# A change to a kernel

A Trainium2 kernel in raw Bass. Each change is traced through the code before it is run; then its result is given, and at the end why.

## The inputs

From the reference program:

~~~python
kernel_name = 'mk_vit_tower_d2_tok_img1024_r4_daf3ff'
~~~

The reference program's inputs, by name, type and shape:

~~~text
x: float32 [32, 3, 96, 96]
L0_tok_ln1_g: float32 [768]
L0_tok_ln1_b: float32 [768]
L0_tok_W_proj: float32 [768, 256]
L0_tok_b_proj: float32 [256]
L0_tok_ln2_g: float32 [256]
L0_tok_ln2_b: float32 [256]
L0_tok_cls_token: float32 [1, 1, 256]
L0_tok_pos_emb: float32 [1, 37, 256]
L0_attn_W_qkv: float32 [1536, 256]
L0_attn_W_proj: float32 [256, 512]
L0_attn_lambda_q1: float32 [16]
L0_attn_lambda_q2: float32 [16]
L0_attn_lambda_k1: float32 [16]
L0_attn_lambda_k2: float32 [16]
L0_ffn_w_gate: float32 [768, 256]
L0_ffn_w_up: float32 [768, 256]
L0_ffn_w_down: float32 [256, 768]
L1_attn_Wq: float32 [256, 256]
L1_attn_Wk: float32 [256, 256]
L1_attn_Wv: float32 [256, 256]
L1_attn_g_scale: float32 []
L1_ffn_Wq: float32 [256, 256]
L1_ffn_routers: float32 [255, 256]
L1_ffn_leaf_keys: float32 [256, 256]
L1_ffn_leaf_values: float32 [256, 256]
L1_ffn_Wout_w: float32 [256, 256]
L1_ffn_Wout_b: float32 [256]
~~~

## The kernel

This version passes the check below. Parts that the changes do not touch are left out, as marked.

~~~python
from contextlib import ExitStack
import math
import numpy as np
import concourse.bass as bass
from concourse import mybir
F32 = mybir.dt.float32
I16 = mybir.dt.int16
U16 = mybir.dt.uint16
ALU = mybir.AluOpType
ACT = mybir.ActivationFunctionType
AX = mybir.AxisListType
P = 128
IMGS = 32
PATCH = 36
TOK = PATCH + 1
NT = IMGS * TOK
CH = 4
CI = IMGS // CH
CT = CI * TOK
CP = CI * PATCH
PAIRS = CI // 2
ED = 256
ET = ED // P
PD = 768
PT6 = PD // P
HEADS = 16
# ... lines 27 to 30 left out
GAP = 64
PW = GAP + TOK
# ... lines 33 to 37 left out
C_ID, C_BD, C_MASK, C_COS, C_SIN, C_END = 0, 128, 256, 264, 301, 338
V_G1, V_B1, V_BP, V_G2, V_B2, V_CLS, V_WB, V_POS, V_END = 0, 6, 12, 14, 16, 18, 20, 22, 22 + 2 * TOK
def bc(ap, shape):
    return ap.to_broadcast(shape)
# ... lines 42 to 44 left out
        def sb(name, shape, dt=F32):
            return top.enter_context(nc.sbuf_tensor(name, shape, dt))
        K = {}
        K["h"] = sb("h", [P, ET, NT])
        K["xn"] = sb("xn", [P, ET, NT])
# ... lines 50 to 54 left out
        K["w1qk"] = sb("w1qk_sb", [P, ET, 2 * ED])
# ... lines 56 to 60 left out
        K["mask1"] = sb("mask1", [P, HT])
# ... lines 62 to 65 left out
        K["pr"] = sb("pr", [P, 4 * HT * GAP])
        K["vx"] = sb("vx", [P, CI, 2, HT * 32])
# ... lines 68 to 80 left out
def tokenizer(nc, K, xT, wtok, vecs, lams, gsc, cst, wqkT, wvT, wprojT, w_up, w_gate, w_down, w1qkT, w1vT):
    h, cs, vec, ident = K["h"], K["cst"], K["vec"], K["ident"]
    with ExitStack() as st:
        def sb(name, shape, dt=F32):
            return st.enter_context(nc.sbuf_tensor(name, shape, dt))
        def ps(name, shape):
            return st.enter_context(nc.psum_tensor(name, shape, F32))
        def sem(name):
            return st.enter_context(nc.semaphore(name))
# ... lines 90 to 95 left out
        sq = sb("t_sq", [P, PT6, CP])
# ... lines 97 to 108 left out
        raw = sb("raw_w", [P, 3, IT * ED])
# ... lines 110 to 135 left out
        sq_ready = sem("sq_ready")
# ... lines 137 to 216 left out
                def project(c):
                    pe.wait_ge(xc_ready, c + 1)
                    if c >= 2:
                        pe.wait_ge(zr_ready, c - 1)
                    for t in range(ET):
                        for k in range(PT6):
                            last = nc.tensor.matmul(p_z[:, c % 2, t, 0:CP], wg[:, k, t * P:(t + 1) * P],
                                                    xc[:, c % 2, k, :], start=(k == 0), stop=(k == PT6 - 1))
                    last.then_inc(z_ready, 1)
# ... lines 226 to 296 left out
                def square(c):
                    act.wait_ge(xc_ready, c + 1)
                    if c >= 1:
                        act.wait_ge(qs_half, c)
                    nc.scalar.activation(sq[:], xc[:, c % 2], ACT.Square).then_inc(sq_ready, 1)
# ... lines 302 to 431 left out
                nc.vector.tensor_scalar(K["mask1"][:], cs[:, C_MASK:C_MASK + HT], K["neglam"][:, 1:2], None, ALU.mult)
# ... lines 433 to 462 left out
def layernorm(nc, K, name, nth):
    h, xn = K["h"], K["xn"]
    with ExitStack() as st:
        def sb(n, shape, dt=F32):
            return st.enter_context(nc.sbuf_tensor(f"{name}_{n}", shape, dt))
        xc = sb("xc", [P, CH, ET, CT])
        sq = sb("sq", [P, CH, ET, CT])
# ... lines 470 to 511 left out
def diff_attention(nc, K):
    h, xn, cs, ident = K["h"], K["xn"], K["cst"], K["ident"]
    NU = ET * PAIRS
    BW = HT * TOK
    with ExitStack() as st:
        def sb(n, shape, dt=F32):
            return st.enter_context(nc.sbuf_tensor(f"da_{n}", shape, dt))
        def ps(n, shape):
            return st.enter_context(nc.psum_tensor(f"da_{n}", shape, F32))
        def sem(n):
            return st.enter_context(nc.semaphore(f"da_{n}"))
        xg, vx = K["xg"], K["vx"]
        pr = K["pr"][:].rearrange("p (s a b) -> p s a b", s=4, b=GAP)
# ... lines 525 to 528 left out
        kx = sb("kx", [P, ET, 2, CI, HT, TOK])
        vt = sb("vt", [P, PAIRS, 512])
        ex = sb("ex", [P, 4, 2 * HT, TOK])
        pts = sb("pts", [P, 2, 4 * PW])
        ot = sb("ot", [P, 4, CT])
        mx = sb("mx", [P, 2, 2 * HT])
        sm = sb("sm", [P, 2, 2 * HT])
        rc = sb("rc", [P, 4, 2 * HT])
        p_s = ps("p_s", [P, 2, 2, 512])
        p_t = ps("p_t", [P, 512])
        p_o = ps("p_o", [P, 512])
        p_v = ps("p_v", [P, 2, 512])
        xg_ready = sem("xg_ready")
        qk_ready = sem("qk_ready")
        rot_ready = sem("rot_ready")
        rot_used = sem("rot_used")
        kx_dve = sem("kx_dve")
        kx_act = sem("kx_act")
        v_ready = sem("v_ready")
        vt_ready = sem("vt_ready")
        vx_ready = sem("vx_ready")
        s_ready = sem("s_ready")
        max_ready = sem("max_ready")
        sub_ready = sem("sub_ready")
        exp_ready = sem("exp_ready")
        sum_ready = sem("sum_ready")
        inv_ready = sem("inv_ready")
        rc_ready = sem("rc_ready")
        norm_ready = sem("norm_ready")
        p_ready = sem("p_ready")
        pt_ready = sem("pt_ready")
        pts_ready = sem("pts_ready")
        pv_ready = sem("pv_ready")
        ot_ready = sem("ot_ready")
        y_ready = sem("y_ready")
        h_done = sem("h_done")
        JOBS = [("k", 0), ("q", 0), ("k", 1), ("q", 1)]
        def span(c):
            return bass.ds(c * CT, CT)
        with nc.Block() as block:
            @block.gpsimd
            def _(pool):
# ... lines 571 to 581 left out
                def units(c, first=False):
                    for u in range(NU):
                        e = ex[0:PW, u % 4]
                        pool.wait_ge(rc_ready, c * NU + u + 1)
                        nc.gpsimd.tensor_tensor(e, e, bc(rc[0:PW, u % 4].unsqueeze(2), [PW, 2 * HT, TOK]),
                                                ALU.mult).then_inc(norm_ready, 1)
                        pool.wait_ge(norm_ready, c * NU + u + 1)
                        if not first or u >= 4:
                            pool.wait_ge(pt_ready, c * NU + u - 4 + 1 + 1)
                        nc.gpsimd.tensor_tensor(pr[0:PW, u % 4, :, 0:TOK], e[:, 0:HT], e[:, HT:2 * HT],
                                                ALU.add).then_inc(p_ready, 1)
# ... lines 593 to 610 left out
            def _(pe):
                def job(c, j, first=False):
# ... lines 613 to 624 left out
                def values(c, p, first=False):
                    if p == 0:
                        pe.wait_ge(xg_ready, c + 1)
                        if not first:
                            pe.wait_ge(h_done, c)
                    if p >= 2:
                        pe.wait_ge(vt_ready, c * PAIRS + p - 1)
                    for k in range(ET):
                        both = xg[:, k, 2 * p:2 * p + 2, :].rearrange("p a b -> p (a b)")
                        last = nc.tensor.matmul(p_v[0:PW, p % 2, :], both[:, 0:PW], K["wv"][:, k, :],
                                                start=(k == 0), stop=(k == ET - 1))
                    last.then_inc(v_ready, 1)
                def scores(c, u):
# ... lines 638 to 646 left out
                    for m in range(2):
                        img = 2 * p + m
# ... lines 649 to 654 left out
                def turn(c, u):
                    pe.wait_ge(p_ready, c * NU + u + 1 + 1)
                    pe.wait_ge(pts_ready, c * NU + u + 1)
                    for hp in range(4):
                        src = pr[0:PW, u % 4, 2 * hp:2 * hp + 2, :].rearrange("p a b -> p (a b)")
                        last = nc.tensor.transpose(p_t[0:PW, hp * PW:(hp + 1) * PW], src[:, 0:PW], ident[0:PW, 0:PW])
                    last.then_inc(pt_ready, 1)
                def attend(c, u):
# ... lines 663 to 677 left out
                def project(c, t, more=True):
                    if t == 0:
                        pe.wait_ge(ot_ready, c * NU + NU + 1)
                        if more:
                            pe.wait_ge(vt_ready, (c + 2) * PAIRS)
                    for k in range(4):
                        last = nc.tensor.matmul(p_v[:, t, 0:CT], K["wp"][:, k, t * P:(t + 1) * P],
                                                ot[:, k, :], start=(k == 0), stop=(k == 3))
                    if t == ET - 1:
                        last.then_inc(y_ready, 1)
                def steps(c, lo, hi, first=False, more=True):
# ... lines 689 to 713 left out
            def _(act):
                def gather(c):
                    nc.scalar.copy(xg[:, :, :, 0:TOK],
                                   xn[:, :, span(c)].rearrange("p t (a b) -> p t a b", b=TOK)).then_inc(xg_ready, 1)
                def expand(c, t, heads):
                    act.wait_ge(rot_used, c * 8 + 4 * t + 2 + 1)
                    for hh in heads:
                        for half in range(2):
                            last = nc.scalar.activation(
                                kx[:, t, half, :, hh, :], kr[:, t, half].rearrange("p (a b) -> p a b", b=TOK),
                                ACT.Copy, scale=K["mask0"][:, hh:hh + 1])
                        last.then_inc(kx_act, 1)
                def values(c, p):
                    if p == 0:
                        act.wait_ge(vx_ready, c * (PAIRS * 4 * 16) + 1)
                    act.wait_ge(v_ready, c * PAIRS + p + 1)
                    nc.scalar.copy(vt[0:PW, p, :], p_v[0:PW, p % 2, :]).then_inc(vt_ready, 1)
                def steps(c, lo, hi, more=True):
# ... lines 732 to 765 left out
            def _(dve):
# ... lines 767 to 777 left out
                def expand(c, t, heads):
                    dve.wait_ge(rot_used, c * 8 + 4 * t + 2 + 1)
                    for hh in heads:
                        for half in range(2):
                            last = nc.vector.tensor_scalar(
                                kx[:, t, half, :, hh, :], kr[:, t, half].rearrange("p (a b) -> p a b", b=TOK),
                                K["mask0"][:, hh:hh + 1], None, ALU.mult)
                        last.then_inc(kx_dve, 1)
                def steps(c, lo, hi, first=False, more=True):
                    for s in range(lo, hi):
                        if s < NU:
                            dve.wait_ge(s_ready, c * NU + s + 1)
                            sc = p_s[0:PW, s % 2, :, 0:BW].rearrange("p a (b c) -> p a b c", c=TOK)
                            nc.vector.tensor_reduce(mx[0:PW, s % 2].rearrange("p (a b) -> p a b", a=2), sc,
                                                    AX.X, ALU.max).then_inc(max_ready, 1)
                            dve.wait_ge(max_ready, c * NU + s + 1)
                            if not first:
                                dve.wait_ge(p_ready, c * NU + s - 4 + 1 + 1)
                            nc.vector.tensor_tensor(
                                ex[0:PW, s % 4].rearrange("p (a b) c -> p a b c", a=2), sc,
                                bc(mx[0:PW, s % 2].rearrange("p (a b) -> p a b", a=2).unsqueeze(3), [PW, 2, HT, TOK]),
                                ALU.subtract).then_inc(sub_ready, 1)
                        if 1 <= s <= NU:
                            u = s - 1
                            dve.wait_ge(exp_ready, c * NU + u + 1)
                            nc.vector.tensor_reduce(sm[0:PW, u % 2], ex[0:PW, u % 4], AX.X, ALU.add).then_inc(sum_ready, 1)
                            dve.wait_ge(sum_ready, c * NU + u + 1)
                            nc.vector.reciprocal(rc[0:PW, u % 4], sm[0:PW, u % 2]).then_inc(inv_ready, 1)
                            dve.wait_ge(inv_ready, c * NU + u + 1)
                            nc.vector.tensor_scalar(rc[0:PW, u % 4, HT:2 * HT], rc[0:PW, u % 4, HT:2 * HT],
                                                    K["neglam"][0:PW, 0:1], None, ALU.mult).then_inc(rc_ready, 1)
                        if s < 4:
                            expand(c, 1, [s])
                        if s >= NU and more:
                            rotate(c + 1, s - NU)
                        if s == NU + 1 and more:
                            expand(c + 1, 0, range(4))
                def add(c):
                    dve.wait_ge(y_ready, c + 1 + 1)
                    nc.vector.tensor_tensor(h[:, :, span(c)], h[:, :, span(c)], p_v[:, :, 0:CT], ALU.add).then_inc(h_done, 1)
                rotate(0, 0)
                rotate(0, 1)
                expand(0, 0, range(4))
                rotate(0, 2)
                rotate(0, 3)
                steps(0, 0, 4, first=True)
                with dve.Fori(0, CH - 1) as i:
                    steps(i, 4, NU + 4)
                    steps(i + 1, 0, 4)
                    add(i)
                steps(CH - 1, 4, NU + 4, more=False)
                add(CH - 1)
def quantised_ffn(nc, K):
    h, xn, ident = K["h"], K["xn"], K["ident"]
    with ExitStack() as st:
        def sb(n, shape, dt=F32):
            return st.enter_context(nc.sbuf_tensor(f"ff_{n}", shape, dt))
        def sem(n):
            return st.enter_context(nc.semaphore(f"ff_{n}"))
# ... lines 837 to 839 left out
        uq = sb("uq", [P, IT, NT], I16)
        sg = sb("sg", [P, 2, NT])
        sq = sb("sq", [P, 2, NT], U16)
        xq = sb("xq", [P, ET, NT], I16)
        oq = sb("oq", [P, 2, IT, CT], I16)
        of = gate[:].rearrange("p a b -> p (a b)")[:, 0:2 * IT * CT].rearrange("p (s a b) -> p s a b", s=2, b=CT)
        part = sb("part", [P, 4, IT * CH])
        pmax = sb("pmax", [P, 8])
        grow = sb("grow", [1, 8])
        sc = sb("sc", [P, 24])
        onesr = sb("onesr", [1, P])
        p_t = st.enter_context(nc.psum_tensor("ff_t", [P, 512], F32))
        p_b = st.enter_context(nc.psum_tensor("ff_b", [P, 512], F32))
        p_g = st.enter_context(nc.psum_tensor("ff_g", [P, 2, 2, 512], F32))
        ones_ready = sem("ones_ready")
        xmax = sem("xmax")
        pm_ready = sem("pm_ready")
        turned = sem("turned")
        row_ready = sem("row_ready")
        spread = sem("spread")
        scale = sem("scale")
        xq_int = sem("xq_int")
        x_ready = sem("x_ready")
        gu_ready = sem("gu_ready")
        gu_copied = sem("gu_copied")
        gu_max = sem("gu_max")
        gq_ready = sem("gq_ready")
        uq_ready = sem("uq_ready")
        sg_ready = sem("sg_ready")
        sq_ready = sem("sq_ready")
        act_ready = sem("act_ready")
# ... lines 871 to 878 left out
        h_done = sem("h_done")
# ... lines 880 to 882 left out
        X, INV_X = 0, 1
        GMAX, GATE, INV_G, TO_GATE = 2, 3, 4, 5
# ... lines 885 to 887 left out
        def cols(c):
            return slice(c * CT, (c + 1) * CT)
        with nc.Block() as block:
            @block.tensor
            def _(pe):
                def turn_max(n):
                    c, w = ROUND[n]
                    pe.wait_ge(pm_ready, n + 1)
                    for j in range(w):
                        last = nc.tensor.transpose(p_t[0:1, j * P:(j + 1) * P], pmax[:, c + j:c + j + 1], ident)
# ... lines 898 to 941 left out
            def _(act):
                def keep(m, n):
                    c, o = n // (IT // 2), n % (IT // 2) * 2
                    step = m * GS + n
                    act.wait_ge(gu_ready, step + 1)
                    act.wait_ge(gu_max, step + 1)
                    nc.scalar.copy((gate, up)[m][:, o:o + 2, cols(c)], p_g[:, n % 2, :, 0:CT]).then_inc(gu_copied, 1)
                def sigmoid(o):
# ... lines 950 to 953 left out
                    nc.scalar.activation(sg[:, o % 2], gq[:, o], ACT.Sigmoid,
                                         scale=sc[:, GATE:GATE + 1]).then_inc(sg_ready, 1)
# ... lines 956 to 974 left out
            def _(dve):
                nc.vector.memset(onesr[:], 1.0).then_inc(ones_ready, 1)
                steps = [0]
# ... lines 978 to 1023 left out
                def gate_sigmoid(o):
                    dve.wait_ge(sq_ready, o + 1)
                    nc.vector.tensor_tensor(gate[:, o], gq[:, o], sq[:, o % 2], ALU.mult).then_inc(act_ready, 1)
# ... lines 1027 to 1040 left out
                nc.vector.tensor_reduce(pmax[:, 2:3], part[:, 2, 0:IT], AX.X, ALU.max)
                dve.wait_ge(gu_max, 2 * GS)
                nc.vector.tensor_reduce(pmax[:, 3:4], part[:, 1], AX.X, ALU.max).then_inc(pm_ready, 1)
                row_max(2)
                link(nc.vector.tensor_tensor(one(AUMAX, 2), global_max(2), one(UNIT, 2), ALU.mult))
                link(nc.vector.tensor_scalar(one(ACTS, 2), one(AUMAX, 2), QM, 1e-12, ALU.mult, ALU.max))
                link(nc.vector.reciprocal(one(INV_AU, 2), one(ACTS, 2)))
                link(nc.vector.tensor_tensor(one(TO_ACT, 2), one(INV_AU, 2), one(UNIT, 2), ALU.mult))
                nc.vector.tensor_scalar(gq[:, 0], gate[:, 0], one(TO_ACT), None, ALU.mult).then_inc(aq_first, 1)
                link(nc.vector.tensor_tensor(one(PROD), one(ACTS), one(UPS), ALU.mult))
                for o in range(IT):
# ... lines 1052 to 1056 left out
                    nc.vector.tensor_tensor(up[:, o], gq[:, o], uq[:, o], ALU.mult).then_inc(o_ready, 1)
                    dve.wait_ge(o_ready, o + 1)
                    nc.vector.tensor_reduce(part[:, 3, o:o + 1], up[:, o], AX.X, ALU.max,
                                            apply_absolute_value=True).then_inc(o_max, 1)
                dve.wait_ge(o_max, IT)
                nc.vector.tensor_reduce(pmax[:, 4:5], part[:, 3, 0:IT], AX.X, ALU.max).then_inc(pm_ready, 1)
                row_max(3)
                link(nc.vector.tensor_scalar(one(PMAX), global_max(3), one(PROD), None, ALU.mult))
                link(nc.vector.tensor_scalar(one(OUT), one(PMAX), QM, 1e-12, ALU.mult, ALU.max))
                link(nc.vector.reciprocal(one(INV_O), one(OUT)))
                link(nc.vector.tensor_scalar(one(TO_OUT), one(INV_O), one(PROD), None, ALU.mult))
                for c in range(CH + 1):
                    if c < CH:
                        nc.vector.tensor_scalar(oq[:, c % 2], up[:, :, cols(c)], one(TO_OUT), None,
                                                ALU.mult).then_inc(oq_ready, 1)
                        dve.wait_ge(oq_ready, c + 1)
                        if c >= 2:
                            dve.wait_ge(y_ready, c - 1)
                        nc.vector.tensor_copy(of[:, c % 2], oq[:, c % 2]).then_inc(of_ready, 1)
                    if c >= 1:
                        dve.wait_ge(y_ready, c)
                        if c < CH:
                            dve.wait_ge(of_ready, c + 1)
                        nc.vector.scalar_tensor_tensor(out=h[:, :, cols(c - 1)], in0=p_g[:, (c - 1) % 2, :, 0:CT],
                                                       scalar=one(OUT), in1=h[:, :, cols(c - 1)],
                                                       op0=ALU.mult, op1=ALU.add).then_inc(h_done, 1)
def cosine_attention(nc, K):
# ... lines 1084 to 1089 stand in the diff
        def ps(n, shape):
            return st.enter_context(nc.psum_tensor(f"ca_{n}", shape, F32))
        def sem(n):
# ... lines 1093 to 1098 stand in the diff
        inv = sb("inv", [P, 2, ET, CT])
        qn = sb("qn", [P, ET, CT])
        kn = sb("kn", [P, ET, CT])
        kx = sb("kx", [P, ET, CI, HT, TOK])
        vx = sb("vx", [P, CI, HT, 2, HD])
        vs = sb("vs", [P, PAIRS, HT, 2, HD])
        ex = sb("ex", [P, 4, HEADS, TOK])
        pts = sb("pts", [P, 2, 2, 4 * PW])
        mx = sb("mx", [P, 2, HEADS])
        sm = sb("sm", [P, 2, HEADS])
        rc = sb("rc", [P, 4, HEADS])
        p_s = ps("p_s", [P, 2, 2, 512])
        p_t = ps("p_t", [P, 512])
        p_o = ps("p_o", [P, 512])
        p_x = ps("p_x", [P, 2, 512])
# ... lines 1114 to 1125 stand in the diff
        vs_ready = sem("vs_ready")
        vx_ready = sem("vx_ready")
        s_ready = sem("s_ready")
        max_ready = sem("max_ready")
        sub_ready = sem("sub_ready")
        exp_ready = sem("exp_ready")
        sum_ready = sem("sum_ready")
        rc_ready = sem("rc_ready")
        p_ready = sem("p_ready")
        pt_ready = sem("pt_ready")
        pts_ready = sem("pts_ready")
        pv_ready = sem("pv_ready")
        h_done = sem("h_done")
        def span(c):
            return bass.ds(c * CT, CT)
        with nc.Block() as block:
            @block.gpsimd
# ... lines 1143 to 1158 stand in the diff
            def _(sp):
                def send(c):
                    for b in range(2):
# ... lines 1162 to 1389 stand in the diff
    NN = LEAVES - 1
    with ExitStack() as st:
        def sb(n, shape, dt=F32):
            return st.enter_context(nc.sbuf_tensor(f"tr_{n}", shape, dt))
        def ps(n, shape):
            return st.enter_context(nc.psum_tensor(f"tr_{n}", shape, F32))
        def sem(n):
            return st.enter_context(nc.semaphore(f"tr_{n}"))
        wq = sb("wq", [P, ET, ED])
        wr = sb("wr", [P, ET, NN])
        lf = sb("lf", [P, ET, LEAVES])
        wo = sb("wo", [P, ET, ED])
        route = sb("route", [P, ET, NN])
        leafo = sb("leafo", [P, ET, ED])
# ... lines 1404 to 1410 left out
        p_t = ps("p_t", [P, 2, 512])
# ... lines 1412 to 1427 left out
        with nc.Block() as block:
            @block.sync
            def _(sp):
                sp.dma_start(wq[:], wq1).then_inc(w_in, 16)
                sp.dma_start(wr[:], routT).then_inc(w_in, 16)
                sp.dma_start(lf[:], leafT).then_inc(w_in, 16)
                sp.dma_start(wo[:], woutT).then_inc(w_in, 16)
                for c in range(CH):
                    sp.wait_ge(y_ready, c + 1)
                    sp.dma_start(outT[:, :, c * CT:(c + 1) * CT], y[:, :, c * CT:(c + 1) * CT]).then_inc(stored, 16)
                sp.wait_ge(stored, CH * 16)
# ... lines 1439 to 1499 left out
            def _(dve):
                done = 0
                for a, b in HALF:
                    dve.wait_ge(sig_ready, b)
                    n = b - a
                    for lv in range(DEPTH):
                        w = 2 ** lv
                        src, dst = (lpb, lpa) if lv % 2 else (lpa, lpb)
                        pair = dst[:, a:b, 0:2 * w].rearrange("p n (c s) -> p n c s", s=2)
# ... lines 1509 to 1529 left out
def constants():
# ... lines 1531 to 1535 left out
    inv = (np.float32(1.0) / np.float32(10000.0) ** (np.arange(0, 2 * HD, 2, dtype=np.float32) / np.float32(2 * HD)))
# ... lines 1537 to 1576 left out
~~~

## The check

Each version is built for the chip and then run in the instruction-level simulator with its race detector on. The run must end, and the outputs must be finite and agree with the reference within bounds. A version can fail by a data race, a semaphore race, a deadlock, NaN or inf, wrong values, a read of memory that it has not written, or a refusal by the build. The simulator fills memory that was never written with NaN and refuses most reads of bytes that still belong to an earlier tile.

## Change 1, to the kernel above

~~~diff
--- before.py
+++ after.py
@@ -1084,6 +1084,8 @@
     h, xn, cs, ident = K["h"], K["xn"], K["cst"], K["ident"]
     NU = PAIRS
     BW = HT * TOK
+    HI = CI // 2
+    HC = HI * TOK
     with ExitStack() as st:
         def sb(n, shape, dt=F32):
             return st.enter_context(nc.sbuf_tensor(f"ca_{n}", shape, dt))
@@ -1093,6 +1095,7 @@
             return st.enter_context(nc.semaphore(f"ca_{n}"))
         xg = K["xg"]
         pr = K["pr"][:].rearrange("p (s a b) -> p s a b", s=2, b=GAP)
+        raw = sb("raw", [P, 2, ET, CT])
         sq = sb("sq", [P, 2, ET, CT])
         ss = sb("ss", [P, 2, ET, CT])
         ls = sb("ls", [P, 2, ET, CT])
@@ -1114,12 +1117,14 @@
         init = sem("init")
         xg_ready = sem("xg_ready")
         qk_ready = sem("qk_ready")
+        raw_kept = sem("raw_kept")
         sq_ready = sem("sq_ready")
         ss_ready = sem("ss_ready")
         ss_kept = sem("ss_kept")
         log_ready = sem("log_ready")
         inv_ready = sem("inv_ready")
-        qk_normed = sem("qk_normed")
+        kn_ready = sem("kn_ready")
+        qn_ready = sem("qn_ready")
         kx_dve = sem("kx_dve")
         kx_act = sem("kx_act")
         v_ready = sem("v_ready")
@@ -1143,16 +1148,16 @@
             def _(pool):
                 nc.gpsimd.memset(vx[:], 0.0).then_inc(init, 1)
                 nc.gpsimd.memset(vs[:], 0.0).then_inc(init, 1)
-                for counter in (sub_ready, pv_ready, h_done, pts_ready, pt_ready, p_ready, vx_ready):
-                    pool.sem_inc(counter, 1)
-                def units(c):
-                    for u in range(NU):
-                        pool.wait_ge(rc_ready, c * NU + u + 1)
-                        pool.wait_ge(pt_ready, (c * NU + max(u - 1, 0)) * 2 + 1)
-                        nc.gpsimd.tensor_tensor(pr[0:PW, u % 2, :, 0:TOK], ex[0:PW, u % 4],
-                                                bc(rc[0:PW, u % 4].unsqueeze(2), [PW, HEADS, TOK]),
+                def units(c, first=False):
+                    for s in range(NU):
+                        u = c * NU + s
+                        pool.wait_ge(rc_ready, u + 1)
+                        if not first or s >= 2:
+                            pool.wait_ge(pt_ready, (u - 2) * 2 + 2)
+                        nc.gpsimd.tensor_tensor(pr[0:PW, s % 2, :, 0:TOK], ex[0:PW, s % 4],
+                                                bc(rc[0:PW, s % 4].unsqueeze(2), [PW, HEADS, TOK]),
                                                 ALU.mult).then_inc(p_ready, 1)
-                units(0)
+                units(0, first=True)
                 with pool.Fori(1, CH) as i:
                     units(i)
             @block.sync
@@ -1162,228 +1167,305 @@
                         sp.wait_ge(vs_ready, c * 2 + b + 1)
                         sp.dma_start(vx[GAP:GAP + TOK, 4 * b:4 * b + 4:2], vs[0:TOK, 2 * b:2 * b + 2]).then_inc(vx_ready, 16)
                         sp.dma_start(vx[0:TOK, 4 * b + 1:4 * b + 4:2], vs[GAP:GAP + TOK, 2 * b:2 * b + 2]).then_inc(vx_ready, 16)
-                sp.wait_ge(init, 2)
                 send(0)
                 with sp.Fori(1, CH) as i:
                     send(i)
             @block.tensor
             def _(pe):
-                def job(c, j):
-                    pe.wait_ge(sub_ready, c * NU + 1)
-                    for t in range(ET):
-                        o = (1 - j) * ED + t * P
-                        for k in range(ET):
-                            last = nc.tensor.matmul(p_s[:, j, t, 0:CT], K["w1qk"][:, k, o:o + P],
-                                                    xn[:, k, span(c)], start=(k == 0), stop=(k == ET - 1))
+                def project(n, j, t, first=False):
+                    bank = t if j == 0 else 1 - t
+                    if j == 1:
+                        pe.wait_ge(ss_kept, n * 4 + t + 1)
+                    elif t == 0:
+                        if not first:
+                            pe.wait_ge(ss_kept, n * 4)
+                    elif not first:
+                        pe.wait_ge(vs_ready, (n - 1) * 2)
+                    o = (1 - j) * ED + t * P
+                    for k in range(ET):
+                        last = nc.tensor.matmul(p_x[:, bank, 0:CT], K["w1qk"][:, k, o:o + P],
+                                                xn[:, k, span(n)], start=(k == 0), stop=(k == ET - 1))
                     last.then_inc(qk_ready, 1)
-                def squares(c, j, first=False):
-                    pe.wait_ge(sq_ready, c * 2 + j + 1)
-                    if j:
-                        pe.wait_ge(ss_kept, c * 2 + 1)
-                    elif not first:
-                        pe.wait_ge(vs_ready, c * 2)
-                    for t in range(ET):
-                        last = nc.tensor.matmul(p_x[:, t, 0:CT], cs[:, C_BD:C_BD + P], sq[:, j, t],
-                                                start=True, stop=True)
-                    last.then_inc(ss_ready, 1)
-                def values(c):
-                    pe.wait_ge(xg_ready, c + 1)
-                    pe.wait_ge(ss_kept, c * 2 + 2)
-                    for p in range(PAIRS):
+                def squares(n, j, t, first=False):
+                    pe.wait_ge(sq_ready, n * 4 + 2 * j + t + 1)
+                    if j == 0 and t == 0:
+                        pe.wait_ge(raw_kept, n * 4 + 2)
+                    if j == 0 and t == 1 and not first:
+                        pe.wait_ge(vs_ready, (n - 1) * 2 + 1)
+                    nc.tensor.matmul(p_x[:, 1 - t, 0:CT], cs[:, C_BD:C_BD + P], sq[:, j, t],
+                                     start=True, stop=True).then_inc(ss_ready, 1)
+                def values(c, b, more):
+                    if b == 0:
+                        pe.wait_ge(xg_ready, c + 1)
+                        if more:
+                            pe.wait_ge(raw_kept, (c + 1) * 4 + 1)
+                    elif more:
+                        pe.wait_ge(ss_kept, (c + 1) * 4 + 3)
+                    if not more:
+                        pe.wait_ge(ss_kept, (c + 1) * 4)
+                    for q in range(2):
+                        p = 2 * b + q
                         for k in range(ET):
                             both = xg[:, k, 2 * p:2 * p + 2, :].rearrange("p a b -> p (a b)")
-                            last = nc.tensor.matmul(p_x[0:PW, p // 2, (p % 2) * ED:(p % 2 + 1) * ED], both[:, 0:PW],
+                            last = nc.tensor.matmul(p_x[0:PW, b, q * ED:(q + 1) * ED], both[:, 0:PW],
                                                     K["w1v"][:, k, :], start=(k == 0), stop=(k == ET - 1))
                     last.then_inc(v_ready, 1)
-                def scores(c, u):
-                    if u < 2:
-                        pe.wait_ge(qk_normed, c * 2 + 2)
-                    else:
-                        pe.wait_ge(sub_ready, c * NU + u - 1 + 1)
-                    if u == 0:
-                        pe.wait_ge(kx_dve, c + 1)
-                        pe.wait_ge(kx_act, c + 1)
+                def scores(c, s, first):
+                    if not first or s >= 2:
+                        pe.wait_ge(sub_ready, c * NU + s - 1)
+                    if s % 2 == 0:
+                        for ready in (kx_dve, kx_act, qn_ready):
+                            pe.wait_ge(ready, c * 2 + s // 2 + 1)
                     for m in range(2):
-                        img = 2 * u + m
+                        img = 2 * s + m
                         for t in range(ET):
-                            last = nc.tensor.matmul(p_s[GAP * m:GAP * m + TOK, u % 2, t, 0:BW],
+                            last = nc.tensor.matmul(p_s[GAP * m:GAP * m + TOK, s % 2, t, 0:BW],
                                                     qn[:, t, img * TOK:(img + 1) * TOK],
                                                     kx[:, t, img].rearrange("p a b -> p (a b)"), start=True, stop=True)
                     last.then_inc(s_ready, 1)
-                def turn(c, u, b):
+                def turn(c, s, b, first):
+                    u = c * NU + s
                     if b == 0:
-                        pe.wait_ge(p_ready, c * NU + u + 1 + 1)
-                    pe.wait_ge(pts_ready, (c * NU + u) * 2 + b + 1)
+                        pe.wait_ge(p_ready, u + 1)
+                    if not first or s or b:
+                        pe.wait_ge(pts_ready, u * 2 + b)
                     for hq in range(4):
-                        src = pr[0:PW, u % 2, 8 * b + 2 * hq:8 * b + 2 * hq + 2, :].rearrange("p a b -> p (a b)")
+                        src = pr[0:PW, s % 2, 8 * b + 2 * hq:8 * b + 2 * hq + 2, :].rearrange("p a b -> p (a b)")
                         last = nc.tensor.transpose(p_t[0:PW, hq * PW:(hq + 1) * PW], src[:, 0:PW], ident[0:PW, 0:PW])
                     last.then_inc(pt_ready, 1)
-                def attend(c, u):
-                    if u == 0:
-                        pe.wait_ge(vx_ready, (c + 1) * 64 + 1)
-                    pe.wait_ge(pts_ready, (c * NU + u) * 2 + 2 + 1)
-                    pe.wait_ge(h_done, c * NU + u + 1)
+                def attend(c, s, first):
+                    pair = s % NU
+                    u = c * NU + s
+                    if pair % 2 == 0:
+                        pe.wait_ge(vx_ready, (c if s >= 0 else c - 1) * 64 + 32 * (pair // 2) + 32)
+                    pe.wait_ge(pts_ready, u * 2 + 2)
+                    if not first or s:
+                        pe.wait_ge(h_done, u)
                     for m in range(2):
                         for hp in range(HT):
                             col = (hp // 4) * 2 * TOK + m * TOK
                             last = nc.tensor.matmul(
                                 p_o[32 * (hp % 4):32 * (hp % 4) + 32, col:col + TOK],
-                                vx[0:PW, 2 * u + m, hp].rearrange("p a b -> p (a b)"),
-                                pts[0:PW, u % 2, hp // 4, (hp % 4) * PW + GAP * m:(hp % 4) * PW + GAP * m + TOK],
+                                vx[0:PW, 2 * pair + m, hp].rearrange("p a b -> p (a b)"),
+                                pts[0:PW, pair % 2, hp // 4, (hp % 4) * PW + GAP * m:(hp % 4) * PW + GAP * m + TOK],
                                 start=True, stop=True)
                     last.then_inc(pv_ready, 1)
-                def units(c, more):
-                    for s in range(NU + 3):
+                def steps(c, first=False, more=True):
+                    for s in range(NU if more else NU + 3):
                         if s < NU:
-                            scores(c, s)
-                        elif more and s < NU + 2:
-                            job(c + 1, s - NU)
-                        if 2 <= s < NU + 2:
-                            turn(c, s - 2, 0)
-                        if more and s > NU:
-                            squares(c + 1, s - NU - 1)
-                        if s >= 3:
-                            attend(c, s - 3)
-                        if 2 <= s < NU + 2:
-                            turn(c, s - 2, 1)
-                    if more:
-                        values(c + 1)
-                pe.wait_ge(init, 2)
+                            scores(c, s, first)
+                        turns = (not first or s >= 2) and s - 2 < NU
+                        if more and s == 0:
+                            project(c + 1, 0, 0)
+                        if turns:
+                            turn(c, s - 2, 0, first)
+                        if more:
+                            if s == 0:
+                                if first:
+                                    pe.wait_ge(ss_kept, 4)
+                                    project(c + 1, 0, 1, first=True)
+                                else:
+                                    project(c + 1, 0, 1)
+                            if s == 1:
+                                squares(c + 1, 0, 0)
+                                squares(c + 1, 0, 1)
+                            if s == 2:
+                                squares(c + 1, 1, 0)
+                                squares(c + 1, 1, 1)
+                        if not first or s >= 3:
+                            attend(c, s - 3, first)
+                        if turns:
+                            turn(c, s - 2, 1, first)
+                        if s == 0:
+                            values(c, 0, more)
+                        if more and s == 1:
+                            project(c + 1, 1, 0)
+                            project(c + 1, 1, 1)
+                        if s == 3:
+                            values(c, 1, more)
                 for j in range(2):
-                    job(0, j)
-                for j in range(2):
-                    squares(0, j, first=True)
-                values(0)
-                with pe.Fori(0, CH - 1) as i:
-                    units(i, True)
-                units(CH - 1, False)
+                    for t in range(ET):
+                        project(0, j, t, first=True)
+                    for t in range(ET):
+                        squares(0, j, t, first=True)
+                steps(0, first=True)
+                with pe.Fori(1, CH - 1) as i:
+                    steps(i)
+                steps(CH - 1, more=False)
             @block.scalar
             def _(act):
-                def gather(c):
+                def gather(c, first=False):
+                    if not first:
+                        act.wait_ge(v_ready, c * 2)
                     nc.scalar.copy(xg[:, :, :, 0:TOK],
                                    xn[:, :, span(c)].rearrange("p t (a b) -> p t a b", b=TOK)).then_inc(xg_ready, 1)
-                def square(c, j):
-                    act.wait_ge(qk_ready, c * 2 + j + 1)
-                    nc.scalar.activation(sq[:, j], p_s[:, j, :, 0:CT], ACT.Square).then_inc(sq_ready, 1)
-                def inverse(c, j):
-                    act.wait_ge(ss_kept, c * 2 + j + 1)
+                def square(n, j, t):
+                    act.wait_ge(raw_kept, n * 4 + 2 * j + t + 1)
+                    nc.scalar.activation(sq[:, j, t], raw[:, j, t], ACT.Square).then_inc(sq_ready, 1)
+                def inverse(n, j):
+                    act.wait_ge(ss_kept, n * 4 + 2 * j + 2)
                     nc.scalar.activation(ls[:, j], ss[:, j], ACT.Ln, scale=L2_SCALE).then_inc(log_ready, 1)
-                    act.wait_ge(log_ready, c * 2 + j + 1)
+                    act.wait_ge(log_ready, n * 2 + j + 1)
                     nc.scalar.activation(inv[:, j], ls[:, j], ACT.Exp, scale=-0.5,
                                          bias=K["eps"][:, 1:2]).then_inc(inv_ready, 1)
-                def expand(c):
-                    act.wait_ge(qk_normed, c * 2 + 1)
+                def expand(n, half, first=False):
+                    act.wait_ge(kn_ready, n + 1)
+                    if not first:
+                        act.wait_ge(s_ready, n * NU + 2 * half - 2)
                     for t in range(ET):
                         for hh in range(5, HT):
-                            last = nc.scalar.activation(kx[:, t, :, hh, :], kn[:, t].rearrange("p (a b) -> p a b", b=TOK),
-                                                        ACT.Copy, scale=K["mask1"][:, hh:hh + 1])
+                            last = nc.scalar.activation(
+                                kx[:, t, half * HI:(half + 1) * HI, hh, :],
+                                kn[:, t, half * HC:(half + 1) * HC].rearrange("p (a b) -> p a b", b=TOK),
+                                ACT.Copy, scale=K["mask1"][:, hh:hh + 1])
                     last.then_inc(kx_act, 1)
-                def values(c, b):
+                def values(c, b, first=False):
+                    act.wait_ge(v_ready, c * 2 + b + 1)
+                    if not first:
+                        act.wait_ge(pv_ready, (c - 1) * NU + 2 * b + 2)
+                    if not first or b:
+                        act.wait_ge(vx_ready, c * 64 + b * 32)
                     v = p_x[:, b].rearrange("p (q a b c) -> p q a b c", q=2, a=2, c=HD)
                     im = slice(4 * b, 4 * b + 4, 2)
                     im1 = slice(4 * b + 1, 4 * b + 4, 2)
                     pp = slice(2 * b, 2 * b + 2)
+                    nc.scalar.copy(vs[0:TOK, pp, :, 1, :], v[0:TOK, :, 1])
+                    nc.scalar.copy(vs[GAP:PW, pp, :, 0, :], v[GAP:PW, :, 0])
                     nc.scalar.copy(vx[0:TOK, im, :, 0, :], v[0:TOK, :, 0])
-                    nc.scalar.copy(vs[0:TOK, pp, :, 1, :], v[0:TOK, :, 1])
-                    nc.scalar.copy(vx[GAP:PW, im1, :, 1, :], v[GAP:PW, :, 1])
-                    nc.scalar.copy(vs[GAP:PW, pp, :, 0, :], v[GAP:PW, :, 0]).then_inc(vs_ready, 1)
-                def units(c, more):
-                    for s in range(NU + 2):
+                    nc.scalar.copy(vx[GAP:PW, im1, :, 1, :], v[GAP:PW, :, 1]).then_inc(vs_ready, 1)
+                def steps(c, first=False, more=True):
+                    for s in range(NU if more else NU + 2):
+                        u = c * NU + s
+                        if s == 0 and not first:
+                            gather(c)
                         if s < NU:
-                            act.wait_ge(sub_ready, c * NU + s + 1 + 1)
-                            nc.scalar.activation(ex[0:PW, s % 4], ex[0:PW, s % 4], ACT.Exp).then_inc(exp_ready, 1)
-                        elif more:
-                            square(c + 1, s - NU)
+                            act.wait_ge(sub_ready, u + 1)
+                            nc.scalar.activation(ex[0:PW, s], ex[0:PW, s], ACT.Exp).then_inc(exp_ready, 1)
                         if s == 0:
-                            act.wait_ge(v_ready, c + 1)
-                            act.wait_ge(vx_ready, c * 64 + 1)
-                            act.wait_ge(pv_ready, c * NU + 1)
-                        if s < 2:
-                            values(c, s)
+                            expand(c, 1, first)
+                        if more and s == 0:
+                            square(c + 1, 0, 0)
+                            square(c + 1, 0, 1)
+                        for b in range(2):
+                            if not first or s >= 2:
+                                act.wait_ge(pt_ready, (u - 2) * 2 + b + 1)
+                                nc.scalar.copy(pts[0:PW, s % 2, b], p_t[0:PW, 0:4 * PW]).then_inc(pts_ready, 1)
+                            if more and b == 0:
+                                if s == 1:
+                                    inverse(c + 1, 0)
+                                if s == 2:
+                                    inverse(c + 1, 1)
                         if more and s == 1:
-                            gather(c + 1)
-                        if s >= 2:
-                            u = s - 2
-                            for b in range(2):
-                                act.wait_ge(pt_ready, (c * NU + u) * 2 + b + 1 + 1)
-                                nc.scalar.copy(pts[0:PW, u % 2, b], p_t[0:PW, 0:4 * PW]).then_inc(pts_ready, 1)
-                    if more:
-                        for j in range(2):
-                            inverse(c + 1, j)
-                        expand(c + 1)
+                            square(c + 1, 1, 0)
+                            square(c + 1, 1, 1)
+                        if s == 0:
+                            values(c, 0, first)
+                        if more and s == 3:
+                            expand(c + 1, 0)
+                        if s == 3:
+                            values(c, 1, first)
+                gather(0, first=True)
                 act.wait_ge(init, 2)
-                gather(0)
                 for j in range(2):
-                    square(0, j)
-                for j in range(2):
+                    for t in range(ET):
+                        square(0, j, t)
                     inverse(0, j)
-                expand(0)
-                with act.Fori(0, CH - 1) as i:
-                    units(i, True)
-                units(CH - 1, False)
+                expand(0, 0, first=True)
+                steps(0, first=True)
+                with act.Fori(1, CH - 1) as i:
+                    steps(i)
+                steps(CH - 1, more=False)
             @block.vector
             def _(dve):
-                def keep(c, j):
-                    dve.wait_ge(ss_ready, c * 2 + j + 1)
-                    nc.vector.tensor_scalar(ss[:, j], p_x[:, :, 0:CT], 1e-24, None, ALU.max).then_inc(ss_kept, 1)
-                def normalise(c, j):
-                    dve.wait_ge(inv_ready, c * 2 + j + 1)
-                    nc.vector.tensor_tensor((kn, qn)[j][:], p_s[:, j, :, 0:CT], inv[:, j], ALU.mult).then_inc(qk_normed, 1)
-                def expand(c):
-                    dve.wait_ge(qk_normed, c * 2 + 1)
+                def keep_raw(n, j, first=False):
+                    for t in range(ET):
+                        dve.wait_ge(qk_ready, n * 4 + 2 * j + t + 1)
+                        if t == 0 and not first:
+                            dve.wait_ge(qn_ready if j else kn_ready, n * 2 if j else n)
+                        nc.vector.tensor_copy(raw[:, j, t], p_x[:, 1 - t if j else t, 0:CT]).then_inc(raw_kept, 1)
+                def keep_sums(n, j):
+                    for t in range(ET):
+                        dve.wait_ge(ss_ready, n * 4 + 2 * j + t + 1)
+                        nc.vector.tensor_scalar(ss[:, j, t], p_x[:, 1 - t, 0:CT], 1e-24, None, ALU.max).then_inc(ss_kept, 1)
+                def normalise_keys(n, first=False):
+                    dve.wait_ge(inv_ready, n * 2 + 1)
+                    if not first:
+                        dve.wait_ge(kx_dve, n * 2)
+                        dve.wait_ge(kx_act, n * 2)
+                    nc.vector.tensor_tensor(kn[:], raw[:, 0], inv[:, 0], ALU.mult).then_inc(kn_ready, 1)
+                def normalise_queries(n, half, first=False):
+                    if half == 0:
+                        dve.wait_ge(inv_ready, n * 2 + 2)
+                    if not first:
+                        dve.wait_ge(s_ready, n * NU + 2 * half - 2)
+                    part = slice(half * HC, (half + 1) * HC)
+                    nc.vector.tensor_tensor(qn[:, :, part], raw[:, 1, :, part], inv[:, 1, :, part],
+                                            ALU.mult).then_inc(qn_ready, 1)
+                def expand(n, half, first=False):
+                    dve.wait_ge(kn_ready, n + 1)
+                    if not first:
+                        dve.wait_ge(s_ready, n * NU + 2 * half - 2)
                     for t in range(ET):
                         for hh in range(5):
                             last = nc.vector.tensor_scalar(
-                                kx[:, t, :, hh, :], kn[:, t].rearrange("p (a b) -> p a b", b=TOK),
+                                kx[:, t, half * HI:(half + 1) * HI, hh, :],
+                                kn[:, t, half * HC:(half + 1) * HC].rearrange("p (a b) -> p a b", b=TOK),
                                 K["mask1"][:, hh:hh + 1], None, ALU.mult)
                     last.then_inc(kx_dve, 1)
-                def add(c, u):
-                    dve.wait_ge(pv_ready, c * NU + u + 1 + 1)
-                    pair = bass.ds(c * CT + u * 2 * TOK, 2 * TOK)
+                def add(c, s):
+                    dve.wait_ge(pv_ready, c * NU + s + 1)
+                    pair = bass.ds(c * CT + s * 2 * TOK, 2 * TOK)
                     nc.vector.tensor_tensor(h[:, :, pair], h[:, :, pair],
                                             p_o[:, 0:4 * TOK].rearrange("p (a b) -> p a b", a=2),
                                             ALU.add).then_inc(h_done, 1)
-                def units(c, more):
-                    for s in range(NU + 1):
-                        if s >= 4:
-                            add(c, s - 4)
+                def steps(c, first=False, more=True):
+                    for s in range(NU if more else NU + 4):
+                        u = c * NU + s
                         if s < NU:
-                            dve.wait_ge(s_ready, c * NU + s + 1)
+                            dve.wait_ge(s_ready, u + 1)
                             sc = p_s[0:PW, s % 2, :, 0:BW].rearrange("p a (b c) -> p a b c", c=TOK)
                             nc.vector.tensor_reduce(mx[0:PW, s % 2].rearrange("p (a b) -> p a b", a=2), sc,
                                                     AX.X, ALU.max).then_inc(max_ready, 1)
-                            dve.wait_ge(max_ready, c * NU + s + 1)
-                            dve.wait_ge(p_ready, c * NU + 1)
+                            dve.wait_ge(max_ready, u + 1)
+                            if not first:
+                                dve.wait_ge(p_ready, u - 3)
                             nc.vector.tensor_tensor(
-                                ex[0:PW, s % 4].rearrange("p (a b) c -> p a b c", a=2), sc,
+                                ex[0:PW, s].rearrange("p (a b) c -> p a b c", a=2), sc,
                                 bc(mx[0:PW, s % 2].rearrange("p (a b) -> p a b", a=2).unsqueeze(3), [PW, 2, HT, TOK]),
                                 ALU.subtract).then_inc(sub_ready, 1)
-                        if s >= 1:
-                            u = s - 1
-                            dve.wait_ge(exp_ready, c * NU + u + 1)
-                            nc.vector.tensor_reduce(sm[0:PW, u % 2], ex[0:PW, u % 4], AX.X, ALU.add).then_inc(sum_ready, 1)
-                            dve.wait_ge(sum_ready, c * NU + u + 1)
-                            nc.vector.reciprocal(rc[0:PW, u % 4], sm[0:PW, u % 2]).then_inc(rc_ready, 1)
-                    add(c, 1)
-                    if more:
-                        keep(c + 1, 0)
-                        add(c, 2)
-                        keep(c + 1, 1)
-                        normalise(c + 1, 0)
-                        add(c, 3)
-                        expand(c + 1)
-                        normalise(c + 1, 1)
-                    else:
-                        add(c, 2)
-                        add(c, 3)
-                for j in range(2):
-                    keep(0, j)
-                normalise(0, 0)
-                expand(0)
-                normalise(0, 1)
-                with dve.Fori(0, CH - 1) as i:
-                    units(i, True)
-                units(CH - 1, False)
+                        if not first:
+                            add(c, s - 4)
+                        if (not first or s >= 1) and s <= NU:
+                            dve.wait_ge(exp_ready, u)
+                            nc.vector.tensor_reduce(sm[0:PW, (s - 1) % 2], ex[0:PW, (s - 1) % 4], AX.X,
+                                                    ALU.add).then_inc(sum_ready, 1)
+                            dve.wait_ge(sum_ready, u)
+                            nc.vector.reciprocal(rc[0:PW, (s - 1) % 4], sm[0:PW, (s - 1) % 2]).then_inc(rc_ready, 1)
+                        if more and s == 0:
+                            keep_raw(c + 1, 0)
+                        if s == 0:
+                            normalise_queries(c, 1, first)
+                            expand(c, 1, first)
+                        if more and s == 1:
+                            keep_sums(c + 1, 0)
+                            keep_raw(c + 1, 1)
+                        if more and s == 2:
+                            normalise_keys(c + 1)
+                            keep_sums(c + 1, 1)
+                        if more and s == 3:
+                            normalise_queries(c + 1, 0)
+                            expand(c + 1, 0)
+                keep_raw(0, 0, first=True)
+                keep_sums(0, 0)
+                keep_raw(0, 1, first=True)
+                normalise_keys(0, first=True)
+                keep_sums(0, 1)
+                expand(0, 0, first=True)
+                normalise_queries(0, 0, first=True)
+                steps(0, first=True)
+                with dve.Fori(1, CH - 1) as i:
+                    steps(i)
+                steps(CH - 1, more=False)
 def tree_ffn(nc, K, wq1, routT, leafT, woutT, outT):
     h, xn, vec, ident = K["h"], K["xn"], K["vec"], K["ident"]
     NTT = (NT + P - 1) // P
~~~

### Trace

1. The hunks in order.
   - Constants: `HI = 4`, `HC = 148`.
   - New SBUF `raw [P, 2, ET, CT]`, 4736 bytes per partition.
   - Semaphores: `raw_kept`, `kn_ready` and `qn_ready` are added; `qk_normed` goes.
   - Pool: the seven `sem_inc` go, and the `pr` writer waits on `pt_ready` at `(u - 2) * 2 + 2`.
   - SP: its `init` wait goes.
   - PE: `job`, which wrote `p_s`, becomes `project`, which writes `p_x`; `squares`, `values`, `scores`, `turn`, `attend` and the step order are rewritten.
   - ACT: squares from `raw`, half expansions, reordered values.
   - DVE: `keep_raw`, `keep_sums`, half normalisation, reordered adds.

2. Pool. Unit 0 waits `rc_ready` 1, unit 1 waits 2. Unit 2 reuses slot 0 and waits `pt_ready` 2, so both turns of unit 0 are done. Unit 15 waits 28, both turns of unit 13. With `c * NU + s`, the slot `s % 2` equals the unit's parity. This ring holds.

3. Does dropping `init` on SP and PE expose `vx` or `vs`? ACT keeps `act.wait_ge(init, 2)` before any write of them. SP goes through `vs_ready`, and PE's `attend` through `vx_ready`. The memsets are therefore ordered first.

4. Does any `p_x` bank get overwritten early?
   - Prologue: `project(0,0,0)` takes bank 0 and `(0,0,1)` bank 1. `squares(0,0,0)` takes bank 1 after `raw_kept` 2, and `squares(0,0,1)` bank 0. `project(0,1,0)` takes bank 1 after `ss_kept` 1, and `project(0,1,1)` bank 0 after `ss_kept` 2.
   - Chunk 0 steps: `project(1,0,0)` waits `ss_kept` 4. `values(0,0)` takes bank 0 after `raw_kept` 5. `squares(1,0,0)` takes bank 1 after `raw_kept` 6, and `squares(1,0,1)` bank 0 after `vs_ready` 1. `values(0,1)` takes bank 1 after `ss_kept` 7, the sum held there.
   - Middle: `project(2,0,1)` waits `vs_ready` 2.
   - Last chunk: `values(3,1)` has no `vs_ready` wait. It follows `values(3,0)`, which waits `xg_ready` 4. That increment is on `gather(3)`, behind the `values(2,1)` copies on ACT, a strict FIFO queue by the Trainium skill's TensorE page. ACT's earlier bank reads are then behind it. No collision is found.

5. Transfers. ACT `values(0,1)` waits `vx_ready` 32 before it increments `vs_ready` to 2, and SP needs that for the second pair of DMAs. PE's wait at 32 cannot be met by those later ones. Chunk 1 has `vx_ready` 64 before its first copies, and PE's pair 2 of the previous chunk, seen from `c = 1`, waits 64. The count closes.

6. Do `pts` and `p_o` survive? At step s PE issues `turn(s-2,0)`, `attend(s-3)`, `turn(s-2,1)`. The copy of unit v follows `pt_ready` for v, which PE raises after `attend(v-2)`; the TensorE page says matmuls complete in program order. `attend(c, s)` waits `h_done` u, so unit 1 waits for add 0. Negative s gives pairs 1, 2, 3, right for the preceding chunk. The loop totals are 1 + 8 + 7 = 16 attends, and 12 + 4 = 16 adds.

7. Could the new order lock? In chunk 0, PE step 0 needs `kx_dve`, `kx_act` and `qn_ready` at 1, all given in the prologues. DVE step 0 needs `exp_ready` only from s = 1. It then copies raw of chunk 1 after PE's projections, whose waits (`ss_kept` 4) are already met. ACT step 0 squares after `raw_kept` 5 and 6, then takes `v_ready` 1, which PE gives after `raw_kept` 5. PE step 1 needs `sq_ready` 5 and 6 and `vs_ready` 1, all from ACT step 0. In the middle, `add(c, s - 4)` waits for an attend that PE issued one step earlier. No cycle appears.

8. Reuse of `raw`, `kn`, `qn`: `keep_raw(1,0)` waits `kn_ready` 1; `keep_raw(1,1)` waits `qn_ready` 2; `normalise_keys(1)` waits both `kx` counters at 2. Queries for half 0 of chunk 1 wait `s_ready` 2, after units 0 and 1. All hold.

9. Who now writes every byte of `p_s` that DVE reads? The removed `job` wrote `p_s[:, j, t, 0:CT]`: 128 partitions, banks (0,0), (0,1), (1,0), (1,1), columns 0 to 295. `BW = 8 * 37 = 296`, exactly the columns that DVE reads. The only writer left is `scores`, at `p_s[GAP * m:GAP * m + TOK, ...]`: partitions 0 to 36 and 64 to 100. DVE reads `sc = p_s[0:PW, s % 2, :, 0:BW]` with `PW = 101`, so partitions 37 to 63 are in the read.

10. Does another line cover partitions 37 to 63? The diff holds all the engine code of this function, and the pool block sets only `vx` and `vs` and writes `pr`. `project` and `squares` write `p_x`, transposes write `p_t`, attends write `p_o`. `p_s` is allocated afresh as `ca_p_s`, so whatever an earlier phase left belongs to another tensor. The PSUM page says any matmul write sets bits for the whole quadrant but leaves the data on inactive partitions untouched, so the score matmul does not initialise partitions 37 to 63.

11. When is it met? After `s_ready` 1, DVE's first `tensor_reduce` in `steps(0, first=True)` reads banks (0,0) and (0,1) over 101 partitions. No schedule gives 27 of them a writer. That those rows are later dropped by `attend`'s column choice does not remove the read. If it were let through, stale or NaN rows would enter `ex` and the transpose.

12. Weighing: the semaphore and bank traffic traces clean, while the unwritten gap rows of `p_s` are certain and come at the first score. The forecast is a refused read of bytes that this tensor never wrote; NaN on the way is the next likely form, and a pass would need the gap rows to count as initialised by an earlier phase.

Verdict before the run: it reads memory that it has not written, or goes out of bounds (chance of passing: 13 in 100).

### Result

The version read memory that it had not written, or went out of bounds.

~~~text
RuntimeError: Attempt to read data for psum tensor ca_p_s (id: 19) accessed memory that's potentially conflicting with
  - ln_b_mu (line 472, 
~~~

## Trying a fix

Steps 9 to 11 found it: the refused tensor is `ca_p_s`, whose partitions 37 to 63 `scores` never writes. The bytes still belong to `ln_b_mu`, line 472; the message is cut there. DVE must clear them before PE's first `scores`.

~~~diff
--- before.py
+++ after.py
@@ -1119,4 +1119,5 @@
         qk_ready = sem("qk_ready")
         raw_kept = sem("raw_kept")
+        ps_clear = sem("ps_clear")
         sq_ready = sem("sq_ready")
         ss_ready = sem("ss_ready")
@@ -1289,4 +1290,5 @@
                     for t in range(ET):
                         squares(0, j, t, first=True)
+                pe.wait_ge(ps_clear, 1)
                 steps(0, first=True)
                 with pe.Fori(1, CH - 1) as i:
@@ -1456,4 +1458,5 @@
                             normalise_queries(c + 1, 0)
                             expand(c + 1, 0)
+                nc.vector.memset(p_s[0:PW, :, :, 0:BW], 0.0).then_inc(ps_clear, 1)
                 keep_raw(0, 0, first=True)
                 keep_sums(0, 0)
~~~

The memset covers every partition and column that both score slots read. PE waits for `ps_clear` before its first score, and DVE reads only after `s_ready`, so both orders close. Later scores leave the zero gap rows alone, and those give a finite softmax. The separate semaphore leaves ACT's `init` count at 2. The remaining risk is a race in the reordered loop that the early refusal hid. Chance of passing: 80 in 100.

The patched version passed the check.

The run confirms that the gap rows were the fault and shows no second one; the patched version was not run on a chip. The patch cures the fault and keeps all of the change. It adds an order on DVE: `keep_raw(0, 0, first=True)` now stands behind the memset. "DVE must clear them" is too strong: ScalarE can write PSUM too, so ACT's prologue was another place.

## Why change 1 failed

The deciding rule is the check's own: most reads of bytes that still belong to an earlier tile are refused, this one among them. Before the change the removed `job` protected these lines. It filled all 128 partitions of the columns in question before the first score, and the matmuls of `scores` left its data standing in the gap rows.

On a chip those rows hold leftover data. Whether they hurt is unclear: the gap rows pass through the exponential and the transposes, and finite leftovers would drop out when `attend` picks its columns. The deciding rule is the checker's, given with the check and shown in the message.

The trace in hindsight. The forecast was right. Step 9 decided it by comparing the removed writer's 128 partitions with the 101 read and the 74 written; step 10 found no other writer, and both hold. The result settles the condition for a pass in step 12: the earlier phase's leftovers do not count as `ca_p_s` data. The clean semaphore and bank findings of steps 2 to 8 are supported by the patched version, which keeps those waits and passed; steps 4 to 7 sampled trips and did not run all of them. Step 11's choice of the first reduce is likely, since the message as printed names only the tensors.

To carry over. When a write that covered more of a tensor than the remaining ones do is removed or moved to another tensor, compare the partitions and columns the remaining writers cover with those each reader takes, gap rows included.
